# A change to a kernel

A Trainium2 kernel in Tile. Each change is traced through the code before it is run; then its result is given, and at the end why.

## The inputs

From the reference program:

~~~python
kernel_name = 'mk_adaln_ffn_d2_seqx_r8_230b3b'
~~~

The reference program's inputs, by name, type and shape:

~~~text
x: float32 [8, 256, 128]
itok_B_0_2: int32 [8]
itok_B_0_8: int32 [8]
L0_cond_W1: float32 [128, 32]
L0_cond_b1: float32 [32]
L0_cond_v: float32 [32]
L0_ffn_gate_weight: float32 [8, 128]
L0_ffn_w1: float32 [8, 512, 128]
L0_ffn_b1: float32 [8, 512]
L0_ffn_w2: float32 [8, 128, 512]
L0_ffn_b2: float32 [8, 128]
L1_cond_W1: float32 [10, 128, 32]
L1_cond_b1: float32 [10, 32]
L1_cond_W2: float32 [10, 32, 128]
L1_cond_b2: float32 [10, 128]
L1_cond_gamma: float32 [10, 128]
L1_cond_beta: float32 [10, 128]
L1_ffn_gate_w: float32 [128, 8]
L1_ffn_w1: float32 [8, 128, 512]
L1_ffn_b1: float32 [8, 512]
L1_ffn_w2: float32 [8, 512, 128]
L1_ffn_b2: float32 [8, 128]
L1_ffn_gamma: float32 [128]
L1_ffn_beta: float32 [128]
~~~

## The kernel

This version passes the check below. Parts that the changes do not touch are left out, as marked.

~~~python
import itertools
from collections import deque
from contextlib import ExitStack
import concourse.bass as bass
import concourse.tile as tile
from concourse import mybir
from concourse.masks import make_identity
from concourse._compat import with_exitstack
F32 = mybir.dt.float32
I32 = mybir.dt.int32
BF16 = mybir.dt.bfloat16
AF = mybir.ActivationFunctionType
ALU = mybir.AluOpType
AX = mybir.AxisListType
SYNC = mybir.DependencyInfo(mybir.DependencyClass.Sync, mybir.DependencyReason.DATA)
SP, PE, DVE = mybir.EngineType.SP, mybir.EngineType.PE, mybir.EngineType.DVE
ACT, POOL = mybir.EngineType.Activation, mybir.EngineType.Pool
PSUM = bass.MemoryType.PSUM
DRAM = bass.MemoryType.DRAM
B, S, D = 8, 256, 128
P = 128
NT = B * S // P
NG = 4
GT = NT // NG
GN = GT * P
UNITS = [(0, 0, 4), (1, 0, 4), (2, 0, 4), (3, 0, 2), (3, 2, 2)]
NU = len(UNITS)
SLOTS = {2: 17, 3: 21, 4: 39}
E, HC = 8, 4
A = 32
LANE = 64
NL = 10
KTH = 4 * 128 * 6 - 1
NEG = -1.0e30
LN_EPS = 1.0e-5
NSCR = 15
RCAP = NT * P
ROWS = E * RCAP
ROW_BITS = 15
RW = D + 2
NSLOT = SLOTS[NU - 1]
SURE = 36
EARLY = 6
FIRST = 4
CLASSES = 3
SETTLED = max(SLOTS[NU - 2] + E, 4 * EARLY + E - 1)
SETTLED_FIRST = max(SLOTS[NU - 2] + E, 4 * FIRST + E - 1)
PLACED = SURE - 4
LATE = B - EARLY
assert PLACED >= SETTLED and LATE * 2 == GT
NOWHERE = 1 << 20
SEARCH = 16
SEARCH_GAP = 3
CHAIN_GAP = 5
GATES_GAP = 16
DRAIN = 4
LEAD = 5
FORWARD = 3
PRIMED = 3
AHEAD = 2
TOGETHER = 4
C_W1 = 0
C_G0 = C_W1 + A
C_G1 = C_G0 + E
C_B10 = C_G1 + E
C_B20 = C_B10 + E * HC
C_B11 = C_B20 + E
C_B21 = C_B11 + E * HC
C_LG = C_B21 + E
C_LB = C_LG + 1
NCOL = C_LB + 1
XW = D + E + 1
def halves(u):
    g, o, nt = UNITS[u]
    b = (g * GT + o) // 2
    return (b, b + 1) if nt == GT else (b, b)
@with_exitstack
def tile_adaln_ffn_d2(ctx: ExitStack, tc: tile.TileContext, x, ptype, lang, cols, b1v,
                      w10, w20, w11d, w21d, lw1, lw2, lgb, out):
    nc = tc.nc
    xv = x.rearrange("(g b) (p u) d -> g b p u d", b=2, u=2)
    const = ctx.enter_context(tc.tile_pool(name="const", bufs=1))
    first = ctx.enter_context(tc.tile_pool(name="first", bufs=E))
    keep = ctx.enter_context(tc.tile_pool(name="keep", bufs=NG))
    work = ctx.enter_context(tc.tile_pool(name="work", bufs=2))
    small = ctx.enter_context(tc.tile_pool(name="small", bufs=4))
    dram = ctx.enter_context(tc.tile_pool(name="dram", bufs=1, space=DRAM))
    psb = ctx.enter_context(tc.tile_pool(name="psb", bufs=4, space=PSUM))
    psy = ctx.enter_context(tc.tile_pool(name="psy", bufs=2, space=PSUM))
    pss = ctx.enter_context(tc.tile_pool(name="pss", bufs=2, space=PSUM))
    xg, xp = [], []
    for g in range(NG):
        xg.append(keep.tile([P, GT, XW], F32, tag="xg", name=f"xg{g}"))
        xp.append(work.tile([P, 2, S], F32, tag="scr", name=f"xp{g}", bufs=NSCR))
    ptb = const.tile([P, B], I32, name="ptb")
    lgi = const.tile([P, B], I32, name="lgi")
    col = const.tile([P, NCOL], F32, name="col")
    bva = const.tile([A, 2], F32, name="bva")
    ident = const.tile([P, P], F32, name="ident")
    beginning = ExitStack()
    beginning.enter_context(tc.manual_schedule(engines={PE, DVE, ACT, POOL}))
    ones = const.tile([P, P], F32, name="ones")
    nc.vector.memset(ones, 1.0)
    make_identity(nc, ident)
    used = const.tile([P, E], F32, name="used")
    nc.vector.memset(used, 0.0)
    nc.gpsimd.dma_start(out=col, in_=cols)
    nc.gpsimd.dma_start(out=ptb, in_=ptype.partition_broadcast(P))
    for g in range(NG - 1):
        for i, queue in enumerate((nc.sync, nc.scalar)):
            queue.dma_start(out=xp[g][:, i, :], in_=xv[g, i].rearrange("p u d -> p (u d)"))
    nc.sync.dma_start(out=bva, in_=b1v)
    nc.scalar.dma_start(out=xp[NG - 1], in_=xv[NG - 1].rearrange("b p u d -> p b (u d)"))
    nc.sync.dma_start(out=lgi, in_=lang.partition_broadcast(P))
    for g in range(NG):
        for i in range(2):
            nc.sync.dma_start(out=xg[g][:, 2 * i:2 * i + 2, :D], in_=xv[g, i])
    w10s, w20s = [], []
    for e in range(E):
        t = first.tile([P, HC * P], F32, tag="w1", name=f"w10_{e}")
        nc.sync.dma_start(out=t, in_=w10[e])
        w10s.append(t)
        t = first.tile([P, HC, D], F32, tag="w2", name=f"w20_{e}")
        nc.sync.dma_start(out=t, in_=w20[e])
        w20s.append(t)
    for g in range(NG):
        nc.gpsimd.memset(xg[g][:, :, XW - 1:], 1.0)
    of_tile = const.tile([P, 2, 2], F32, name="of_tile")
    nc.gpsimd.memset(of_tile, 1.0)
    for sign, last in ((1, 0), (-1, A - 1)):
        nc.gpsimd.affine_select(out=of_tile, in_=of_tile, pattern=[[-sign * A, 2], [-2 * sign * A, 2]],
                                compare_op=ALU.is_ge, fill=0.0, base=last, channel_multiplier=sign)
    hide = work.tile([P, HC, GN], F32, tag="hT", name="hide")[:, :3, :]
    nc.vector.memset(hide, 0.0)
    for i, (sign, keeps) in enumerate(((-1, ALU.is_ge), (1, ALU.is_ge), (1, ALU.not_equal))):
        nc.gpsimd.affine_select(out=hide[:, i, :], in_=hide[:, i, :],
                                pattern=[[sign, 2], [-sign, 2], [-2 * sign, P]], compare_op=keeps, fill=NEG,
                                base=0, channel_multiplier=2 * sign)
    at_home = const.tile([P, B], F32, name="at_home")
# ... lines 140 to 142 left out
    jrow = const.tile([P, 2], F32, name="jrow")
    nc.gpsimd.iota(jrow, pattern=[[1, 2]], base=0, channel_multiplier=2,
                   allow_small_or_imprecise_dtypes=True)
    ptf = const.tile([P, B], F32, name="ptf")
    nc.gpsimd.tensor_copy(ptf, ptb)
    e0 = const.tile([P, B], F32, name="e0")
    nc.gpsimd.tensor_scalar(e0, ptf, 0.0, None, ALU.is_equal)
    e1 = const.tile([P, B], F32, name="e1")
    nc.gpsimd.tensor_scalar(e1, ptf, 1.0, None, ALU.is_equal)
    kind = const.tile([P, B], I32, name="kind")
# ... lines 153 to 158 left out
    for u, (g, o, nt) in enumerate(UNITS):
        la = const.tile([LANE + A + 1, D + 1], F32, name=f"lw2_{u}")
        las.append(la)
        for i, b in enumerate(halves(u)):
            if nt == GT or not i:
                t = const.tile([P, A], F32, name=f"lw1_{b}")
                nc.sync.dma_start(out=t, in_=lw1[bass.ds(langs[b] * P, P), :])
                lws.append(t)
            nc.sync.dma_start(out=la[i * LANE:i * LANE + A + 1, :], in_=lw2[bass.ds(langs[b] * (A + 1), A + 1), :])
            if nt == GT or not i:
                t = const.tile([P, 2 * D], F32, name=f"lgb_{b}")
                nc.sync.dma_start(out=t, in_=lgb[bass.ds(langs[b], 1), :].rearrange("o w -> (o w)").partition_broadcast(P))
                lgs.append(t)
    logit = const.tile([P, E, NT], F32, name="logit")
    xT, poolT, resid, gd0 = {}, {}, {}, {}
    done = set()
    def scratch(name):
        return work.tile([P, 2, S], F32, tag="scr", name=name, bufs=NSCR)
    front = work.tile([P, HC, GN], F32, tag="hT", name="front").rearrange("p c n -> p (c n)")
# ... lines 178 to 180 left out
    idle = pss.tile([P, GN], F32, tag="sm", name="idle")
    def pass_time(n, weights, rhs):
        for _ in range(n):
            nc.tensor.matmul(idle[:, :rhs.shape[1]], lhsT=weights, rhs=rhs, start=True, stop=True)
    pass_time(6, ones, ones)
    vw = small.tile([P, 2, A], F32, tag="sl", name="vw", bufs=1)
    nc.vector.memset(vw, 0.0)
    bv = const.tile([P, 2], F32, name="bv")
    def turned_tokens(g):
        tp = psb.tile([P, GT, P], F32, tag="big", name=f"xTp{g}")
        for t in range(GT):
            nc.tensor.transpose(tp[:, t, :], xp[g][:, t // 2, t % 2 * P:(t % 2 + 1) * P], ident)
        xT[g] = keep.tile([P, GN], F32, tag="xT", name=f"xT{g}")
        (nc.scalar.copy if g < NG - 1 else nc.vector.tensor_copy)(xT[g], tp.rearrange("p t d -> p (t d)"))
    units, inner, gps = {}, {}, {}
    def products(g):
        units[g] = psb.tile([P, P], F32, tag="big", name=f"units{g}")
        for t in range(GT):
            nc.tensor.matmul(units[g][t * A:(t + 1) * A, :], lhsT=col[:, C_W1:C_W1 + A],
                             rhs=xT[g][:, t * P:(t + 1) * P], start=True, stop=True)
    def bent(g):
        inner[g] = const.tile([P, P], F32, name=f"inner{g}")
        nc.scalar.activation(inner[g], units[g], AF.Tanh, bias=bv[:, 0:1])
    gates_at, gates_of = {}, {}
    def gate_logits(g):
        gates_at[g] = psb.tile([P, P], F32, tag="big", name=f"g0p{g}")
        for t in range(GT):
            nc.tensor.matmul(gates_at[g][t * A:(t + 1) * A, :], lhsT=col[:, C_G0:C_G0 + A],
                             rhs=xT[g][:, t * P:(t + 1) * P], start=True, stop=True)
    def gates_down(g):
        gates_of[g] = work.tile([P, P], F32, tag="gT", name=f"g0s{g}")
        nc.scalar.copy(gates_of[g], gates_at[g])
    def gates_turned(g, space):
        gates_at[g] = space[0].tile([P, GT, A], F32, tag=space[1], name=f"g0t{g}")
        nc.tensor.transpose(gates_at[g].rearrange("p t c -> p (t c)"), gates_of[g], ident)
    def taken(g):
        nc.scalar.copy(xg[g][:, :, D:D + E], gates_at[g][:, :, :E])
    sp = pss.tile([P, S], F32, tag="sm", name="scp")
    def scores(groups):
        for u in range(2):
            for g in groups:
                nc.tensor.matmul(sp[g * A:(g + 1) * A, :].rearrange("b (p u) -> b p u", u=2)[:, :, u],
                                 lhsT=vw[:, u, :], rhs=inner[g], start=True, stop=True)
# ... lines 224 to 227 left out
    bvp = psy.tile([P, 2], F32, tag="y", name="bvp")
# ... lines 229 to 245 left out
    out8 = const.tile([P, 3], F32, name="out8")
    for i, flag in enumerate((e0, e1)):
        own = small.tile([P, B], F32, tag="own", name=f"own{i}", bufs=2)
# ... lines 249 to 252 left out
    cnt = const.tile([P, 2, B], F32, name="cnt")
    def places(jt):
        c1 = small.tile([P, 2], F32, tag="c1", name=f"c1_{jt}")
        nc.vector.tensor_scalar(c1[:, 0:1], jrow[:, jt:jt + 1], float(2 - S), None, ALU.add)
        nc.vector.tensor_scalar(c1[:, 1:2], jrow[:, jt:jt + 1], -1.0, 1.0, ALU.mult, ALU.add)
        nc.vector.tensor_scalar(cnt[:, jt, :], e0, c1[:, 0:1], float(S - 1), ALU.mult, ALU.add)
        nc.vector.scalar_tensor_tensor(cnt[:, jt, :], e1, c1[:, 1:2], cnt[:, jt, :], ALU.mult, ALU.add)
    def table(b):
        return nc.values_load(kind[0:1, b:b + 1], engines=(DVE,), min_val=0, max_val=2,
                              skip_runtime_bounds_check_because="2 - 2 e0 - e1, of flags")
    tables = {0: table(0)}
    places(0)
    slp = psy.tile([P, NG, 2, 2], F32, tag="y", name="slp")
# ... lines 266 to 268 left out
    sl = const.tile([P, NG, 2, 2], F32, name="sl")
# ... lines 270 to 284 left out
    tops = [psb.tile([P, S], F32, tag="big", name="top0"), pss.tile([P, S], F32, tag="sm", name="top1")]
    idle = pss.tile([P, GN], F32, tag="sm", name="idle2")
    for g in range(1, NG):
        pair = psb.tile([P, 2, S], F32, tag="big", name=f"tops{g}")
# ... lines 289 to 298 left out
    def probs(b):
        g, i = b // 2, b % 2
        m = scratch(f"probs{b}")
        at = tables.pop(b) if b in tables else table(b)
        nc.vector.tensor_tensor(m, hide[:, bass.ds(at, 1), :].rearrange("p k (t j) -> p (k t) j", t=2),
                                tops[b].unsqueeze(1).to_broadcast([P, 2, S]), ALU.subtract)
        for lt in range(2):
            nc.scalar.activation(m[:, lt, :], m[:, lt, :], AF.Exp, bias=sl[:, g, lt, i:i + 1])
        masks[b] = m
    pooled = {}
    def pool(b, space):
        m, g, i = masks[b], b // 2, b % 2
        pp = space[0].tile([P, 2, XW], F32, tag=space[1], name=f"poolp{b}")
        for jt in range(2):
            for lt in range(2):
                nc.tensor.matmul(pp[:, jt, :], lhsT=m[:, lt, jt * P:(jt + 1) * P], rhs=xg[g][:, 2 * i + lt, :],
                                 start=(lt == 0), stop=(lt == 1))
        pooled[b] = pp
    def scaled(b):
        pp = pooled[b]
        rs = small.tile([P, 2], F32, tag="rs", name=f"rs{b}")
        nc.vector.tensor_tensor(rs, pp[:, :, XW - 1], cnt[:, :, b], ALU.mult)
        nc.vector.reciprocal(rs, rs)
        pooled[b] = scratch(f"pooled{b}")[:, :, :D]
        nc.vector.tensor_tensor(pooled[b], pp[:, :, :D], rs.unsqueeze(2).to_broadcast([P, 2, D]), ALU.mult)
        nc.vector.tensor_tensor(logit.rearrange("p e t -> p t e")[:, 2 * b:2 * b + 2, :], pp[:, :, D:D + E],
                                rs.unsqueeze(2).to_broadcast([P, 2, E]), ALU.mult)
    def turned(g, space):
        tp = space[0].tile([P, GT, P], F32, tag=space[1], name=f"poolTp{g}")
        for t in range(GT):
            nc.tensor.transpose(tp[:, t, :], pooled[2 * g + t // 2][:, t % 2, :], ident)
        poolT[g] = keep.tile([P, GN], F32, tag="poolT", name=f"poolT{g}")
        nc.vector.tensor_copy(poolT[g], tp.rearrange("p t d -> p (t d)"))
        done.add(("pool", g))
# ... lines 333 to 336 left out
    BIG, Y, SM = (psb, "big"), (psy, "y"), (pss, "sm")
# ... lines 338 to 349 left out
    def poolings():
        pool(7, SM)
        for b in (2, 3, 7):
            scaled(b)
        yield
        yield
        for g in range(1, NG):
            turned(g, SM)
            yield
            yield
    nhalf = const.tile([P, GT], F32, name="nhalf")
    begin = nc.gpsimd.memset(nhalf, -0.5)
    tc.add_manual_dep(begin.ins, apart.ins.name, SYNC, reason="leaves the vector engine its port until then")
    rank = const.tile([P, E], F32, name="rank")
    nc.gpsimd.iota(rank, pattern=[[-1, E]], base=E, channel_multiplier=0,
                   allow_small_or_imprecise_dtypes=True)
    tri = const.tile([P, P], BF16, name="tri")
# ... lines 367 to 369 left out
    one16 = const.tile([P, P], BF16, name="one16")
    nc.gpsimd.memset(one16, 1.0)
    eoff = const.tile([P, E], F32, name="eoff")
    nc.gpsimd.iota(eoff, pattern=[[RCAP, E]], base=0, channel_multiplier=0,
                   allow_small_or_imprecise_dtypes=True)
    dest = const.tile([P, 2, NT], I32, name="dest")
    nc.gpsimd.iota(dest.rearrange("p s (n t) -> p s n t", t=2), pattern=[[1, 2], [4 * P, B], [2, 2]], base=0,
                   channel_multiplier=4)
    full = const.tile([P, NT], F32, name="full")
    nc.gpsimd.iota(full, pattern=[[P, NT]], base=P, channel_multiplier=0,
                   allow_small_or_imprecise_dtypes=True)
    begun = const.tile([P, NT], F32, name="begun")
    nc.gpsimd.iota(begun, pattern=[[P, NT]], base=1, channel_multiplier=0,
                   allow_small_or_imprecise_dtypes=True)
    upto = const.tile([P, E, E], F32, name="upto")
# ... lines 385 to 387 left out
    kth = const.tile([P, NSLOT], F32, name="kth")
    nc.gpsimd.iota(kth, pattern=[[1, NSLOT]], base=0, channel_multiplier=0,
                   allow_small_or_imprecise_dtypes=True)
    empty = work.tile([P, GT, RW], F32, tag="zr", name="empty", bufs=4)
    nc.gpsimd.memset(empty, 0.0)
    steps = const.tile([P, SEARCH + 1, 3], I32, name="steps")
# ... lines 394 to 403 left out
    nowhere = const.tile([P, GT], F32, name="nowhere")
    nc.gpsimd.memset(nowhere, float(NOWHERE))
    has = [const.tile([LANE + A + 1, S], F32, name=f"ha{i}") for i in range(2)]
# ... lines 407 to 410 left out
    b2p = pss.tile([E, P], F32, tag="sm", name="b2p")
    nc.tensor.transpose(b2p, col[:, C_B21:C_B21 + E], ident)
    b2r = const.tile([E, P], F32, name="b2r")
    nc.vector.tensor_copy(b2r, b2p)
    def rows_to_dram(src, n, name):
        tp = pss.tile([P, P], F32, tag="sm", name=f"gTp_{name}")
        nc.tensor.transpose(tp[:n, :], src, ident)
        ts = work.tile([P, P], F32, tag="gT", name=f"gT_{name}")
        nc.vector.tensor_copy(ts[:n, :], tp[:n, :])
        d = dram.tile([n, P], F32, name=f"gd_{name}")
        nc.gpsimd.dma_start(out=d, in_=ts[:n, :])
        return d
    def threshold():
        lflat = logit.rearrange("p e t -> p (e t)")
        def below(values, name):
            n = values.shape[1]
            c = small.tile([P, 3], BF16, tag="kc", name=f"kc_{name}")
            for i in range(n):
                flags = small.tile([P, P], BF16, tag="flags", name=f"fl_{name}_{i}", bufs=2)
                with nc.allow_low_precision("counts up to 128, which bf16 holds exactly"):
                    nc.vector.tensor_scalar(flags, lflat, values[:, i:i + 1], None, ALU.is_lt, ALU.add,
                                            accum_out=c[:, i:i + 1])
            tot = pss.tile([P, 3], F32, tag="sm", name=f"kt_{name}")
            nc.tensor.matmul(tot[:, :n], lhsT=one16, rhs=c[:, :n], start=True, stop=True)
            return tot[:, :n]
        tot = below(steps.bitcast(F32)[:, SEARCH, 0:1], "s")
        found = small.tile([P, 1], I32, tag="found", name="found_s")
        nc.vector.tensor_scalar(found, tot, float(KTH), -1.0, ALU.is_gt, ALU.mult)
        for k, low in enumerate((*range(29, 0, -2), 0)):
            n = 3 if low else 1
            trial = small.tile([P, 3], I32, tag="tr", name=f"tr_{low}")[:, :n]
# ... lines 442 to 445 left out
            ok = small.tile([P, 3], F32, tag="ok", name=f"ok_{low}")[:, :n]
            up = small.tile([P, 1], F32, tag="up", name=f"up_{low}")
            nc.vector.tensor_scalar(ok, tot, float(KTH), None, ALU.is_le, ALU.add, accum_out=up)
            bits = small.tile([P, 1], I32, tag="bits", name=f"bits_{low}")
            nc.vector.tensor_scalar(bits, up, float(1 << low), None, ALU.mult)
            after = small.tile([P, 1], I32, tag="found", name=f"found_{low}")
            nc.vector.tensor_tensor(after, found, bits, ALU.bitwise_xor)
            found = after
        gate = const.tile([P, P], F32, name="gate")
# ... lines 455 to 458 left out
    def tokens_first(src, nt, name):
        tp = pss.tile([P, GT, P], F32, tag="sm", name=name)
        for t in range(nt):
            nc.tensor.transpose(tp[:, t, :], src[:, t * P:(t + 1) * P], ident)
        return tp[:, :nt, :]
    def normed(src, dst, name, wait=0):
        nt = src.shape[1]
        mv = small.tile([P, GT, 2], F32, tag="mv", name=f"mv_{name}")
        for t in range(nt):
            st = small.tile([P, 6], F32, tag="st", name=f"st_{name}_{t}")
# ... lines 469 to 472 left out
        ve = small.tile([P, GT], F32, tag="ve", name=f"ve_{name}")[:, :nt]
        nc.vector.tensor_scalar(ve, mv[:, :nt, 1], LN_EPS, None, ALU.add)
        rstd = small.tile([P, GT], F32, tag="rstd", name=f"rstd_{name}")[:, :nt]
        nc.gpsimd.tensor_tensor(rstd, ve, nhalf[:, :nt], ALU.pow)
        yield
        for _ in range(wait):
# ... lines 479 to 486 left out
    def over_experts(v):
        return v.unsqueeze(2).to_broadcast([P, v.shape[1], E])
    def top_one(v, name):
        nt = v.shape[1]
        mx = small.tile([P, GT], F32, tag="mx", name=f"mx_{name}")[:, :nt]
        nc.vector.tensor_reduce(mx, v, AX.X, ALU.max)
        s = small.tile([P, GT, E], F32, tag="s", name=f"s_{name}")[:, :nt, :]
        nc.vector.tensor_tensor(s, v, over_experts(mx), ALU.is_equal)
        nc.vector.tensor_tensor(s, s, rank.unsqueeze(1).to_broadcast([P, nt, E]), ALU.mult)
        ms = small.tile([P, GT], F32, tag="ms", name=f"ms_{name}")[:, :nt]
        nc.vector.tensor_reduce(ms, s, AX.X, ALU.max)
        oh = small.tile([P, GT, E], F32, tag="oh", name=f"oh_{name}")[:, :nt, :]
        nc.vector.tensor_tensor(oh, s, over_experts(ms), ALU.is_equal)
        return oh, mx
    xs = dram.tile([ROWS + GT * P, RW], F32, name="xs")
    ys = dram.tile([2 * NT * P, D], F32, name="ys")
    last, lists, scatters, tiles = [None], {}, [], []
    holding = const.tile([P, CLASSES - 1, E], F32, name="holding")
    b2d = dram.tile([E, P], F32, name="b2d")
    b2all = const.tile([P, E, D], F32, name="b2all")
    w21 = const.tile([P, E, HC * D], F32, name="w21")
    nc.gpsimd.tensor_copy(empty.bitcast(I32)[:, :, D], nowhere)
    nc.sync.dma_start(out=b2d, in_=b2r)
    for e in range(E):
        nc.sync.dma_start(out=w21[:, e, :], in_=w21d[e].rearrange("p c d -> p (c d)"))
    nc.sync.dma_start(out=b2all.rearrange("p e d -> p (e d)"),
                      in_=b2d.rearrange("e d -> (e d)").partition_broadcast(P))
    for n in range(EARLY, B):
        nc.sync.dma_start(out=ys[n * 4 * P:(n + 1) * 4 * P, :].rearrange("(p t) d -> p t d", t=GT), in_=empty[:, :, :D])
    rows = xs.rearrange("(p m t) c -> p m (t c)", p=P, t=GT)
    nc.sync.dma_start(out=rows, in_=empty.rearrange("p t c -> p (t c)").unsqueeze(1).to_broadcast(list(rows.shape)))
    def cumulated(f, name):
        shape = [P, CLASSES, E, E]
        c3 = small.tile(shape, F32, tag="c3", name=f"c3_{name}", bufs=1)
        nc.vector.tensor_tensor(c3, upto.unsqueeze(1).to_broadcast(shape), f.unsqueeze(2).to_broadcast(shape), ALU.mult)
        cf = small.tile([P, CLASSES, E], F32, tag="cf", name=f"cf_{name}", bufs=2)
        nc.vector.tensor_reduce(cf, c3, AX.X, ALU.add)
        for i in range(1, CLASSES):
            nc.vector.tensor_scalar(cf[:, i, :], cf[:, i, :], cf[:, i - 1, E - 1:], None, ALU.add)
        return cf
    def tiles_of(counts, edges, name, f=None):
        c2 = small.tile([P, E, NT], F32, tag="c2", name=f"c2_{name}", bufs=1)
        nc.vector.tensor_tensor(c2, counts.unsqueeze(2).to_broadcast([P, E, NT]),
                                edges.unsqueeze(1).to_broadcast([P, E, NT]), ALU.is_ge)
        if f is None:
            f = small.tile([P, E], F32, tag="f", name=f"nf_{name}", bufs=2)
        nc.vector.tensor_reduce(f, c2, AX.X, ALU.add)
        return f
    def listed(f, cf, first, k0, k1, name, skip=0):
        n, ne, counted = k1 - k0, CLASSES * E, kth[:, skip:skip + k1 - k0]
        shape = [P, n, ne]
        past = small.tile(shape, F32, tag="past", name=f"past_{name}", bufs=1)
        nc.vector.tensor_tensor(past, counted.unsqueeze(2).to_broadcast(shape),
                                cf.rearrange("p i e -> p (i e)").unsqueeze(1).to_broadcast(shape), ALU.is_ge)
        ek = small.tile([P, n], F32, tag="ek", name=f"ek_{name}", bufs=1)
# ... lines 542 to 544 left out
        step = small.tile([P, ne], F32, tag="step", name=f"step_{name}", bufs=1)
# ... lines 546 to 550 left out
        row = small.tile([P, n], F32, tag="row", name=f"row_{name}", bufs=1)
# ... lines 552 to 558 left out
        rows = const.tile([P, 2, n], I32, name=f"rows_{name}")
# ... lines 560 to 562 left out
    def adapt(u, acc):
        g, o, nt = UNITS[u]
        n, t0 = nt * P, g * GT + o
        batches = range(t0 // 2, (t0 + nt) // 2)
        x2T = work.tile([P, GN], F32, tag="x2T", name=f"x2T{u}")[:, :n]
        nc.vector.tensor_tensor(x2T, acc, xT[g][:, o * P:o * P + n], ALU.add)
        yield
        fp = tokens_first(acc, nt, f"fp{u}")
        x2 = work.tile([P, GT, D], F32, tag="x2", name=f"x2_{u}")[:, :nt, :]
# ... lines 572 to 574 left out
        hp = psb.tile([LANE + A, S], F32, tag="big", name=f"adp{u}")[:, :m]
# ... lines 576 to 582 left out
        dps = [psb.tile([P, 2, D], F32, tag="big", name=f"dp{u}_{i}") for i in range(2)]
# ... lines 584 to 588 left out
        z = work.tile([P, GT, D], F32, tag="xr", name=f"xr{u}")[:, :nt, :]
        for i in range(2):
            part = slice(i * nt // 2, (i + 1) * nt // 2)
            nc.vector.tensor_tensor(z[:, part, :], dps[i][:, :nt // 2, :], x2[:, part, :], ALU.add)
        yield
        last_unit = u == NU - 1
        yield from normed(z, z, f"l{u}", int(last_unit))
        if not last_unit:
            yield
        for i, b in enumerate(batches):
            zb = z[:, 2 * i:2 * i + 2, :]
            nc.vector.tensor_tensor(zb, zb, lgs[b][:, :D].unsqueeze(1).to_broadcast([P, 2, D]), ALU.mult)
            nc.vector.tensor_tensor(zb, zb, lgs[b][:, D:].unsqueeze(1).to_broadcast([P, 2, D]), ALU.add)
            yield
        zr = [work.tile([P, GT, RW], F32, tag="zr", name=f"zr{u}_{s}", bufs=4)[:, :nt, :] for s in range(2)]
        zn = zr[0][:, :, :D]
        yield from normed(z, zn, f"f{u}", 3 * last_unit)
        if nt == GT:
            resid[g] = keep.tile([P, GT, D], F32, tag="xT", name=f"resid{g}")
        elif not o:
            resid[g] = const.tile([P, GT, D], F32, name=f"resid{g}")
        r = resid[g][:, o:o + nt, :]
        nc.gpsimd.tensor_tensor(r, x2, z, ALU.add)
        if not last_unit:
            nc.scalar.copy(zr[1][:, :, :D], zn)
        for s in range(2):
            nc.gpsimd.tensor_copy(zr[s].bitcast(I32)[:, :, D], dest[:, s, t0:t0 + nt])
        for _ in range(CHAIN_GAP if nt == GT else not last_unit):
            yield
        zp = psb.tile([P, GT, P], F32, tag="big", name=f"znp{u}")[:, :nt, :]
        for t in range(nt):
            nc.tensor.transpose(zp[:, t, :], zn[:, t, :], ident)
        if nt == GT:
            zt = keep.tile([P, GN], F32, tag="poolT", name=f"znT{u}")
        else:
            zt = work.tile([P, n], F32, tag="znT", name=f"znT{u}", bufs=1)
        nc.vector.tensor_scalar(zt, zp.rearrange("p t d -> p (t d)"), col[:, C_LG:C_LG + 1],
                                col[:, C_LB:C_LB + 1], ALU.mult, ALU.add)
        yield
        if not last_unit:
            yield
        if nt == GT:
            lq = pss.tile([P, P], F32, tag="sm", name=f"l1q{u}")
            for t in range(nt):
                nc.tensor.matmul(lq[t * A:(t + 1) * A, :], lhsT=col[:, C_G1:C_G1 + A], rhs=zt[:, t * P:(t + 1) * P],
                                 start=True, stop=True)
            ls = work.tile([P, P], F32, tag="gT", name=f"l1s{u}")
            nc.vector.tensor_copy(ls, lq)
            yield
            yield
            lp = pss.tile([P, GT, A], F32, tag="sm", name=f"l1p{u}")
            nc.tensor.transpose(lp.rearrange("p t c -> p (t c)"), ls, ident)
            lp = lp[:, :, :E]
        else:
            lp = pss.tile([P, GT, E], F32, tag="sm", name=f"l1p{u}")[:, :nt, :]
            for t in range(nt):
                nc.tensor.matmul(lp[:, t, :], lhsT=zt[:, t * P:(t + 1) * P], rhs=col[:, C_G1:C_G1 + E],
                                 start=True, stop=True)
        lg = small.tile([P, GT, E], F32, tag="ex", name=f"lg{u}")[:, :nt, :]
        nc.vector.tensor_copy(lg, lp)
        oh1, l1 = top_one(lg, f"p{u}")
        yield
        rest = small.tile([P, GT, E], F32, tag="ex2", name=f"rest{u}")[:, :nt, :]
        nc.vector.scalar_tensor_tensor(rest, oh1, NEG, lg, ALU.mult, ALU.add)
        oh2, l2 = top_one(rest, f"q{u}")
        yield
        th = small.tile([P, GT], F32, tag="den", name=f"th{u}")[:, :nt]
        nc.vector.tensor_tensor(th, l1, l2, ALU.subtract)
        nc.scalar.activation(th, th, AF.Tanh, scale=0.5)
        if last_unit:
            tc.keep_in_program_order(nc.scalar.copy(zr[1][:, :, :D], zn))
        sel = small.tile([P, GT, E], BF16, tag="sel", name=f"sel{u}")[:, :nt, :]
        nc.vector.tensor_tensor(sel, oh1, oh2, ALU.add)
        sofar = small.tile([P, GT + 1, E], BF16, tag="sofar", name=f"sofar{u}", bufs=2)[:, :nt + 1, :]
        if u:
            nc.vector.tensor_copy(sofar[:, 0, :], last[0])
        else:
            nc.vector.memset(sofar[:, 0, :], 0.0)
        for t in range(nt):
            nc.vector.tensor_tensor(sofar[:, t + 1, :], sofar[:, t, :], sel[:, t, :], ALU.add)
        last[0] = sofar[:, nt, :]
        yield
        yield
        kp = pss.tile([P, GT + 1, E], F32, tag="sm", name=f"kp{u}")[:, :nt + 1, :]
        flat = kp.rearrange("p t e -> p (t e)")
        nc.tensor.matmul(flat, lhsT=one16, rhs=sofar.rearrange("p t e -> p (t e)"), start=True, stop=False)
        nc.tensor.matmul(flat[:, :nt * E], lhsT=tri, rhs=sel.rearrange("p t e -> p (t e)"), start=False, stop=True)
        for s in range(2):
            nc.vector.tensor_scalar(zr[s][:, :, D + 1], th, 0.5 - s, 0.5, ALU.mult, ALU.add)
        yield
        at = small.tile([P, GT, E], F32, tag="at", name=f"at_{u}")[:, :nt, :]
        nc.vector.tensor_tensor(at, kp[:, :nt, :], eoff.unsqueeze(1).to_broadcast([P, nt, E]), ALU.add)
        if u in SLOTS:
            counts = small.tile([P, E], F32, tag="counts", name=f"counts{u}", bufs=2)
            nc.vector.tensor_copy(counts, kp[:, nt, :])
        for i, n0 in enumerate((FIRST, EARLY)):
            if t0 + nt == 2 * n0:
                some = small.tile([P, E], F32, tag="some", name=f"some{i}", bufs=1)
                nc.vector.tensor_copy(some, kp[:, nt, :])
                tiles_of(some, begun, f"some{i}", holding[:, i, :])
        for s, oh in enumerate((oh1, oh2)):
            wh = small.tile([P, GT, E], F32, tag="s", name=f"wh{u}_{s}")[:, :nt, :]
            nc.vector.tensor_tensor(wh, oh, at, ALU.mult)
            pos = small.tile([P, GT], I32, tag="pos", name=f"pos{u}_{s}")[:, :nt]
            with nc.allow_low_precision("whole numbers below 2 ** 24"):
                nc.vector.tensor_reduce(pos, wh, AX.X, ALU.add)
            for t in range(nt):
                move = nc.gpsimd.indirect_dma_start(
                    out=xs, out_offset=bass.IndirectOffsetOnAxis(ap=pos[:, t:t + 1], axis=0),
                    in_=zr[s][:, t, :], in_offset=None)
                tc.declare_no_dep(move.ins, group="scattered", reason="no two tokens share a row")
                tc.add_to_no_dep_group("scattered", move.ins)
                scatters.append((u, move.ins.name))
                tc.add_to_no_dep_group(f"scattered {u}", move.ins)
                for v in range(u):
                    if v in SLOTS:
                        tc.declare_no_dep(move.ins, group=f"loads {v}", reason="full tiles get no more rows")
            yield
        if u in SLOTS:
            k0, k1 = SLOTS.get(u - 1, 0), SLOTS[u]
            f = tiles_of(counts, begun if u == NU - 1 else full, str(u))
            at2, f2, new = (small.tile([P, CLASSES, E], F32, tag=t, name=f"{t}{u}", bufs=1) for t in ("at2", "f2", "new"))
            known = [P, CLASSES - 1, E]
            nc.vector.tensor_copy(at2[:, 0, :], used)
            nc.vector.tensor_tensor(at2[:, 1:, :], f.unsqueeze(1).to_broadcast(known), holding, ALU.min)
            nc.vector.tensor_tensor(at2[:, 1:, :], at2[:, 1:, :], used.unsqueeze(1).to_broadcast(known), ALU.max)
            nc.vector.tensor_tensor(f2[:, :CLASSES - 1, :], at2[:, 1:, :], at2[:, :CLASSES - 1, :], ALU.subtract)
            nc.vector.tensor_tensor(f2[:, CLASSES - 1, :], f, at2[:, CLASSES - 1, :], ALU.subtract)
            cf = cumulated(f2, str(u))
            lists[u] = listed(f2, cf, at2, k0, min(k1, SURE), str(u))
            if u == NU - 1:
                total = const.tile([P, 1], I32, name="total")
                nc.vector.tensor_copy(total, cf[:, CLASSES - 1, E - 1:])
                tiles.append(total)
                lists[NU] = listed(f2, cf, at2, SURE, k1, "rest", SURE - k0)
            if u < NU - 1:
                nc.vector.tensor_tensor(new, cf, f2, ALU.subtract)
                nc.vector.tensor_scalar(new, new, -1.0, float(k1 - k0), ALU.mult, ALU.add)
                nc.vector.tensor_scalar(new, new, 0.0, None, ALU.max)
                nc.vector.tensor_tensor(new, new, f2, ALU.min)
                for i in range(CLASSES):
                    nc.vector.tensor_tensor(used, used, new[:, i, :], ALU.add)
    behind = deque()
    waiting = deque()
    def run(key, steps):
        yield from steps
        done.add(key)
    ready = itertools.count(-GATES_GAP)
    gates0 = []
    def pump():
        if gd0:
            n = next(ready)
            if not n:
                gates0.append(gd0[0])
            if waiting and n >= 0 and n % DRAIN == 0:
                waiting.popleft()()
        if behind:
            if next(behind[0], done) is done:
                behind.popleft()
    def finished(key):
        while key not in done:
            pump()
    def layer(name, act, sources, w1s, w2s, cb1, cb2, gates, before, then, early):
        accs, missing = {}, [E] * NU
        def accumulate(u, e, y, bias):
            g, o, nt = UNITS[u]
            n, t0 = nt * P, e * NT + g * GT + o
            gbc = work.tile([P, GN], F32, tag="gbc", name=f"gbc_{name}{u}_{e}", bufs=4)[:, :n]
            nc.sync.dma_start(out=gbc, in_=gates[0][t0:t0 + nt, :].rearrange("t p -> (t p)").partition_broadcast(P))
            begun = u in accs
            if not begun:
                accs[u] = work.tile([P, GN], F32, tag="acc", name=f"acc_{name}{u}", bufs=3)[:, :n]
            part = work.tile([P, GN], F32, tag="part", name=f"part_{name}{u}_{e}")[:, :n] if begun else accs[u]
            if bias is None:
                nc.vector.tensor_tensor(part, y, gbc, ALU.mult)
            else:
                nc.vector.scalar_tensor_tensor(part, y, bias, gbc, ALU.add, ALU.mult)
            if begun:
                nc.vector.tensor_tensor(accs[u], accs[u], part, ALU.add)
            missing[u] -= 1
            if not missing[u]:
                behind.append(run((name, u), then(u, accs[u])))
        def second(u, e, hT):
            nt = UNITS[u][2]
            n = nt * P
            yp = psy.tile([P, GN], F32, tag="y", name=f"yp_{name}{u}_{e}")[:, :n]
            for c in range(HC):
                nc.tensor.matmul(yp, lhsT=w2s[e][:, c, :], rhs=hT[:, c, :], start=(c == 0), stop=(c == HC - 1))
                if nt == GT or c % 2:
                    pump()
            b2 = col[:, cb2 + e:cb2 + e + 1]
            if gates:
# ... lines 781 to 786 left out
        for u, (g, o, nt) in enumerate(UNITS):
            n = nt * P
            finished((before, g))
            for e in range(E):
                hT = work.tile([P, HC, GN], F32, tag="hT", name=f"hT_{name}{u}_{e}")[:, :, :n]
                for c in range(HC):
                    hp = psb.tile([P, GN], F32, tag="big", name=f"hp_{name}{u}_{e}_{c}")[:, :n]
# ... lines 794 to 799 left out
                if due:
                    second(*due.popleft())
                due.append((u, e, hT))
        early()
        second(*due.popleft())
    def listing(k):
        return min(u for u in SLOTS if k < SLOTS[u])
    def slot(k):
        u = listing(k)
        return (lists[NU], k - SURE) if k >= SURE else (lists[u], k - SLOTS.get(u - 1, 0))
    def expert(k, *engines):
        rows, i = slot(k)
        return nc.values_load(rows[0:1, 1, i:i + 1], engines=engines, min_val=0, max_val=E - 1,
                              skip_runtime_bounds_check_because="at most E - 1, a sum of flags")
    weights = {}
    def first_products(k):
        rows, i = slot(k)
        both = nc.values_load(rows[0:1, 0, i:i + 1], engines=(SP,), min_val=0, max_val=((E - 1) << ROW_BITS) + ROWS,
                              skip_runtime_bounds_check_because="at most E - 1, and at most ROWS")
        at = (both & ((1 << ROW_BITS) - 1)).with_bounds(min_val=0, max_val=ROWS)
        ek = (both >> ROW_BITS).with_bounds(min_val=0, max_val=E - 1)
        wt = first.tile([P, HC * P], F32, tag="w1", name=f"wt{k}")
        nc.sync.dma_start(out=wt, in_=w11d.rearrange("e p w -> (e p) w")[bass.ds(ek * P, P), :])
        return at, wt
    def fetch(k):
        u = listing(k)
        for j in range(k, k + FORWARD if k == SLOTS[NU - 2] else k + 1):
            if j not in weights:
                weights[j] = first_products(j)
        at, wt = weights.pop(k)
        xt = work.tile([P, RW], F32, tag="xt", name=f"xt{k}", bufs=LEAD + 2 * AHEAD + 6)
        move = nc.sync.dma_start(out=xt, in_=xs[bass.ds(at, P), :])
        for v, name in scatters if k in (0, *SLOTS.values()) else ():
            if v <= u:
                tc.add_manual_dep(move.ins, name, SYNC, reason="rows of full tiles")
        for v in range(u + 1, NU):
            tc.declare_no_dep(move.ins, group=f"scattered {v}", reason="full tiles get no more rows")
        tc.add_to_no_dep_group(f"loads {u}", move.ins)
        return k, xt, wt
    numbers = {}
    def number(k, engine):
        if (k, engine) not in numbers:
            rows, i = slot(k)
            n = min(TOGETHER, (SLOTS[listing(k)] if k >= SURE else min(SLOTS[listing(k)], SURE)) - k)
            _, some = nc.values_load_multi_w_load_instructions(
                rows[0:1, 1, i:i + n], engines=(engine,), min_val=0, max_val=E - 1,
                skip_runtime_bounds_check_because="at most E - 1, a sum of flags")
            numbers.update(zip([(j, engine) for j in range(k, k + n)], some))
        return numbers[k, engine]
    b1all = col[:, C_B11:C_B11 + E * HC].rearrange("p (e c) -> p e c", e=E)
    def turn(k, xt, wt):
        tp = pss.tile([P, P], F32, tag="sm", name=f"xtp{k}")
        nc.tensor.transpose(tp, xt[:, :D], ident)
        xc = work.tile([P, P], F32, tag="xc", name=f"xc{k}", bufs=AHEAD + 3)
        nc.scalar.activation(xc, tp, AF.Identity, bias=col[:, C_LB:C_LB + 1], scale=col[:, C_LG:C_LG + 1])
        if k >= PLACED:
            home(k, xt)
        return k, xt, wt, xc
    def hidden(k, xt, wt, xc):
        hp = psb.tile([P, HC, P], F32, tag="big", name=f"hps{k}")
        hT = work.tile([P, HC, P], F32, tag="scr", name=f"hs{k}", bufs=NSCR)
        b2 = work.tile([P, GN], F32, tag="gbc", name=f"b2_{k}", bufs=4)[:, :D]
        nc.vector.tensor_tensor(b2, b2all[:, bass.ds(number(k, DVE), 1), :].rearrange("p o d -> p (o d)"),
                                xt[:, D + 1:D + 2].to_broadcast([P, D]), ALU.mult)
        for c in range(HC):
            nc.tensor.matmul(hp[:, c, :], lhsT=wt[:, c * P:(c + 1) * P], rhs=xc, start=True, stop=True)
        for c in range(HC):
            nc.scalar.activation(hT[:, c, :], hp[:, c, :], AF.Gelu, bias=b1all[:, bass.ds(number(k, ACT), 1), c])
        return k, xt, hT, b2
    def output(k, xt, hT, b2):
        ek = expert(k, PE)
        yp = psy.tile([P, D], F32, tag="y", name=f"yps{k}")
        for c in range(HC):
            nc.tensor.matmul(yp, lhsT=hT[:, c, :], rhs=w21[:, bass.ds(ek, 1), c * D:(c + 1) * D],
                             start=(c == 0), stop=(c == HC - 1))
        yt = first.tile([P, HC, D], F32, tag="w2", name=f"yt{k}")[:, 0, :]
        nc.vector.scalar_tensor_tensor(yt, yp, xt[:, D + 1:D + 2], b2, ALU.mult, ALU.add)
        if k >= PLACED:
            return k, yt
        move = nc.gpsimd.indirect_dma_start(
            out=ys, out_offset=bass.IndirectOffsetOnAxis(ap=xt.bitcast(I32)[:, D:D + 1], axis=0),
            in_=yt, in_offset=None, bounds_check=2 * NT * P - 1, oob_is_err=False)
        tc.declare_no_dep(move.ins, group="outputs", reason="no two outputs share a row")
        tc.add_to_no_dep_group("outputs", move.ins)
        for settled, n0, n1 in ((SETTLED_FIRST, 0, FIRST), (SETTLED, FIRST, EARLY)):
            if k >= settled:
                tc.declare_no_dep(move.ins, group=f"settled {n1}", reason="no more outputs for these batches")
            if k == settled - 1:
                for n in range(n0, n1):
                    load(n, slice(0, 2), nc.sync, f"settled {n1}")
    yv = ys.rearrange("(n p t s) d -> n p t (s d)", n=B, t=2, s=2)
    of = out.rearrange("b (p u) d -> b p u d", u=2)
    loaded = deque()
    def load(n, part, queue, group=None):
        y = work.tile([P, 2, 2 * D], F32, tag="scr", name=f"yg{n}_{part.start}", bufs=NSCR)[:, part, :]
        move = queue.dma_start(out=y, in_=yv[n, :, part, :])
        if group:
            tc.add_to_no_dep_group(group, move.ins)
        loaded.append((n, part, y))
    def add():
        n, part, y, o = taken_up()
        nc.vector.tensor_tensor(o, y[:, :, :D], o, ALU.add)
        nc.vector.tensor_tensor(o, o, y[:, :, D:], ALU.add)
        return n, o
    def taken_up():
        n, part, y = loaded.popleft()
        return n, part, y, resid[n // 2][:, n % 2 * 2:n % 2 * 2 + 2, :]
    def store(queue, n, o):
        queue.dma_start(out=of[n], in_=o)
    homes = {}
    def home(k, xt):
        even = small.tile([P, 1], I32, tag="even", name=f"even{k}", bufs=2)
        move = nc.vector.tensor_scalar(even, xt.bitcast(I32)[:, D:D + 1], -2, None, ALU.bitwise_and)
        if k < SURE:
            tc.keep_in_program_order(move)
        at = small.tile([P, 1], F32, tag="atf", name=f"atf{k}", bufs=2)
        nc.vector.tensor_copy(at, even)
        tag, bufs = (("acc", 3), ("part", 2))[k == PLACED]
        homes[k] = work.tile([P, GN], F32, tag=tag, name=f"home{k}", bufs=bufs)
        move = nc.vector.tensor_scalar(homes[k], places[0], at, None, ALU.is_equal)
        if k < SURE:
            tc.keep_in_program_order(move)
    def brought(k, yt, sums, begin, ends=0):
        for i in range(GT):
            nc.tensor.matmul(sums[i // 2][:, i % 2, :], lhsT=homes[k][:, i * P:(i + 1) * P], rhs=yt,
                             start=begin and i % 2 == 0, stop=i // 2 < ends and i % 2 == 1)
    def pairs(name):
        return [psb.tile([P, 2, D], F32, tag="big", name=f"{name}{i}") for i in range(LATE)]
    places = []
    fetched, flipped, hid = deque(), deque(), deque()
    def proceed(ahead, between=lambda: None):
        if len(flipped) > ahead:
            hid.append(hidden(*flipped.popleft()))
        between()
        if len(hid) > ahead:
            output(*hid.popleft())
    def ahead(k):
        if k < SURE:
            finished(("first", listing(k)))
            fetched.append(fetch(k))
    def early():
        for k in range(LEAD + PRIMED):
            ahead(k)
        for _ in range(PRIMED):
            flipped.append(turn(*fetched.popleft()))
    behind.append(run("poolings", poolings()))
    behind.append(run("threshold", threshold()))
    layer("first", AF.Gelu_apprx_tanh, poolT, w10s, w20s, C_B10, C_B20, gates0, "pool", adapt,
          early)
    for _ in range(AHEAD):
        hid.append(hidden(*flipped.popleft()))
    for k in range(PRIMED, SURE):
        ahead(k + LEAD)
        if k == SLOTS[NU - 2]:
            while len(flipped) > 1 or len(hid) > 1:
                proceed(1)
        if k == SETTLED - 1:
            places.append(work.tile([P, GN], F32, tag="part", name="places"))
            tc.keep_in_program_order(nc.gpsimd.iota(
                places[0], pattern=[[4 * P, LATE], [2, 2], [4, P]], base=EARLY * 4 * P, channel_multiplier=0,
                allow_small_or_imprecise_dtypes=True))
            more = nc.values_load(tiles[0][0:1, 0:1], engines=(SP, PE, DVE, ACT, POOL), min_val=0, max_val=NSLOT,
                                  skip_runtime_bounds_check_because="a count of tiles")
        flipped.append(turn(*fetched.popleft()))
        pump()
        proceed(AHEAD, pump)
    while behind:
        pump()
    ending = ExitStack()
    ending.enter_context(tc.manual_schedule(engines={PE, DVE, ACT, POOL, SP}))
    hid.append(hidden(*flipped.popleft()))
    for n in range(EARLY, B):
        load(n, slice(0, 2), nc.sync)
    store(nc.sync, *add())
    placed = [output(*hid.popleft())]
    store(nc.sync, *add())
    placed.append(output(*hid.popleft()))
    hid.append(hidden(*flipped.popleft()))
    late = pairs("late")
    store(nc.sync, *add())
    placed.append(output(*hid.popleft()))
    brought(*placed[0], late, True)
    store(nc.sync, *add())
    placed.append(output(*hid.popleft()))
    for k in range(1, SURE - PLACED):
        brought(*placed[k], late, False, LATE * (k == SURE - PLACED - 1))
    for _ in range(FIRST, EARLY):
        store(nc.sync, *add())
    lasts = [add() for _ in range(LATE)]
    for queue, (n, o), some in zip((nc.sync, nc.scalar), lasts, late):
        nc.vector.tensor_tensor(o, some, o, ALU.add)
        store(queue, n, o)
    with tc.If(more > SURE - SLOTS[NU - 2]):
        rest = pairs("rest")
        for k in range(SURE, NSLOT):
            brought(*output(*hidden(*turn(*fetch(k)))), rest, k == SURE, LATE * (k == NSLOT - 1))
        for (n, o), some in zip(lasts, rest):
            nc.vector.tensor_tensor(o, some, o, ALU.add)
            store(nc.sync, n, o)
    ending.close()
def kernel(**inputs):
    import numpy as _np
    import concourse.bacc as _bacc
    import concourse.tile as _tile
    from concourse import mybir as _mybir
    from concourse.bass_utils import run_bass_kernel_spmd as _run
    i = {k: _np.asarray(v) for k, v in inputs.items()}
    def rows(a):
        return a.reshape(E, HC, P).transpose(2, 0, 1).reshape(P, E * HC)
    cols = _np.concatenate([
        i["L0_cond_W1"], i["L0_ffn_gate_weight"].T, i["L1_ffn_gate_w"],
        rows(i["L0_ffn_b1"]), i["L0_ffn_b2"].T, rows(i["L1_ffn_b1"]), i["L1_ffn_b2"].T,
        i["L1_ffn_gamma"][:, None], i["L1_ffn_beta"][:, None]], axis=1)
    lw2 = _np.zeros((NL, A + 1, D + 1), i["L1_cond_W2"].dtype)
    lw2[:, :A, :D] = i["L1_cond_W2"]
    lw2[:, :A, D] = i["L1_cond_b1"]
    lw2[:, A, :D] = i["L1_cond_b2"]
    arrays = {
        "x": i["x"],
        "ptype": i["itok_B_0_2"],
        "lang": i["itok_B_0_8"],
        "cols": cols,
        "b1v": _np.stack([i["L0_cond_b1"], i["L0_cond_v"]], axis=1),
        "w10": i["L0_ffn_w1"].transpose(0, 2, 1),
        "w20": i["L0_ffn_w2"].transpose(0, 2, 1).reshape(E, HC, P, D).transpose(0, 2, 1, 3),
        "w11": i["L1_ffn_w1"],
        "w21": i["L1_ffn_w2"].reshape(E, HC, P, D).transpose(0, 2, 1, 3),
        "lw1": i["L1_cond_W1"].reshape(NL * D, A),
        "lw2": lw2.reshape(NL * (A + 1), D + 1),
        "lgb": _np.concatenate([i["L1_cond_gamma"], i["L1_cond_beta"]], axis=1),
    }
    nc = _bacc.Bacc("TRN2", target_bir_lowering=False, num_devices=1)
    ins, args = {}, []
    for name, a in arrays.items():
        a = _np.ascontiguousarray(a)
        ins[f"in_{name}_dram"] = a
        args.append(nc.dram_tensor(f"in_{name}_dram", a.shape, _mybir.dt.from_np(a.dtype), kind="ExternalInput").ap())
    args.append(nc.dram_tensor("out_0_dram", (B, S, D), F32, kind="ExternalOutput").ap())
    with _tile.TileContext(nc) as tc:
        tile_adaln_ffn_d2(tc, *args)
    r = _run(nc, [ins], core_ids=[0])
    return r.results[0]["out_0_dram"]
~~~

## The check

Each version is built for the chip and then run in the instruction-level simulator with its race detector on. The run must end, and the outputs must be finite and agree with the reference within bounds. A version can fail by a data race, a semaphore race, a deadlock, NaN or inf, wrong values, a read of memory that it has not written, or a refusal by the build. The simulator fills memory that was never written with NaN and refuses most reads of bytes that still belong to an earlier tile. Tile gives a tile its slot at its first write; tiles of one tag take their slots in the order in which the code first writes them, while other ready work may be reordered; a deadlock over slots is found when the kernel is built.

## Change 1, to the kernel above

~~~diff
--- before.py
+++ after.py
@@ -41,7 +41,7 @@
 NSLOT = SLOTS[NU - 1]
 SURE = 36
 EARLY = 6
-FIRST = 4
+FIRST = 5
 CLASSES = 3
 SETTLED = max(SLOTS[NU - 2] + E, 4 * EARLY + E - 1)
 SETTLED_FIRST = max(SLOTS[NU - 2] + E, 4 * FIRST + E - 1)
@@ -682,9 +682,9 @@
             counts = small.tile([P, E], F32, tag="counts", name=f"counts{u}", bufs=2)
             nc.vector.tensor_copy(counts, kp[:, nt, :])
         for i, n0 in enumerate((FIRST, EARLY)):
-            if t0 + nt == 2 * n0:
+            if t0 < 2 * n0 <= t0 + nt:
                 some = small.tile([P, E], F32, tag="some", name=f"some{i}", bufs=1)
-                nc.vector.tensor_copy(some, kp[:, nt, :])
+                nc.vector.tensor_copy(some, kp[:, 2 * n0 - t0, :])
                 tiles_of(some, begun, f"some{i}", holding[:, i, :])
         for s, oh in enumerate((oh1, oh2)):
             wh = small.tile([P, GT, E], F32, tag="s", name=f"wh{u}_{s}")[:, :nt, :]
@@ -890,8 +890,11 @@
     yv = ys.rearrange("(n p t s) d -> n p t (s d)", n=B, t=2, s=2)
     of = out.rearrange("b (p u) d -> b p u d", u=2)
     loaded = deque()
+    brought_back = []
     def load(n, part, queue, group=None):
-        y = work.tile([P, 2, 2 * D], F32, tag="scr", name=f"yg{n}_{part.start}", bufs=NSCR)[:, part, :]
+        if not brought_back:
+            brought_back.extend(work.tile([P, 2, 2 * D], F32, tag="scr", name=f"yg{m}", bufs=NSCR) for m in range(B))
+        y = brought_back[n][:, part, :]
         move = queue.dma_start(out=y, in_=yv[n, :, part, :])
         if group:
             tc.add_to_no_dep_group(group, move.ins)
@@ -979,7 +982,8 @@
     store(nc.sync, *add())
     placed.append(output(*hid.popleft()))
     brought(*placed[0], late, True)
-    store(nc.sync, *add())
+    for _ in range(FIRST - 3):
+        store(nc.sync, *add())
     placed.append(output(*hid.popleft()))
     for k in range(1, SURE - PLACED):
         brought(*placed[k], late, False, LATE * (k == SURE - PLACED - 1))
~~~

### Trace

1. The hunks, in order.
 - `FIRST` goes from 4 to 5. It feeds `SETTLED_FIRST`, the tuple `(FIRST, EARLY)` in `adapt`, the group bounds in `output`, and two loops at the end.
 - In `adapt`, the condition becomes `t0 < 2 * n0 <= t0 + nt`, and the PSUM read becomes `kp[:, 2 * n0 - t0, :]`. It touches tags "some" and "c2" and the tile `holding`.
 - `load` now creates eight "scr" tiles at its first call and indexes them by `n`.
 - In the ending, one `store(nc.sync, *add())` becomes `FIRST - 3` of them.

2. Constants. `SLOTS[NU - 2]` is `SLOTS[3]` = 21. `SETTLED_FIRST` = max(21 + 8, 20 + 7) = 29; with 4 it was max(29, 23) = 29. `SETTLED` = max(29, 31) = 31, and `PLACED` = 32. The assertion `PLACED >= SETTLED and LATE * 2 == GT` reads 32 >= 31 and 4 == 4. It holds.

3. The condition, unit by unit; (t0, nt) is (0,4), (4,4), (8,4), (12,2), (14,2). For n0 = 5 the bound is 10: only unit 2 has 8 < 10 <= 12. For n0 = 6 the bound is 12: unit 2 has 8 < 12 <= 12, while unit 3 fails 12 < 12. Both halves of `holding` are therefore written once, in unit 2. The first reader is `f.unsqueeze(1)..., holding, ALU.min` under `if u in SLOTS`, first reached at u = 2, later in the same generator. No read comes before the writes.

4. Tags in that loop. "some" has `bufs=1`, and so does "c2". The sequence on the vector engine is copy some0, compare, reduce into `holding[:, 0, :]`, then copy some1, compare, reduce. some0's last reader is the compare before some1's first write, and c2's last reader is the reduce before the next compare. No cycle arises. The new read `kp[:, 2, :]` lies inside shape nt + 1 = 5 entries. It is a vector-engine fp32 PSUM read of [P, 8], which the PSUM page of the Trainium skill allows.

5. What does `kp[:, 2, :]` hold? The first matmul writes `one16` times all five entries of `sofar`. The second adds `tri` times `sel` to entries 0 to nt - 1: `flat[:, :nt * E]`. Entry 4 is thus a pure total, the same on all partitions. Entry 2 is the total before token tile 10 plus a per-partition count within tile 10. The suspicion: is the count for five batches wrong?

6. Following the values. The `tri` fill is among the left-out lines. `at` is `kp` plus `eoff`, whose base is 0, and it is used directly as a row number, so the count must exclude the token itself. If it counts lower partitions, partition 0 adds zero and entry 2 there is exactly the five-batch total. All later steps (`tiles_of`, `at2`, `f2`, `cumulated`, `used`, the printed part of `listed`) are vector operations along the free dimension, with no crossing of partitions. The consumers read partition 0: `rows[0:1, 1, i:i + 1]`, `rows[0:1, 1, i:i + n]`, `rows[0:1, 0, i:i + 1]`, `tiles[0][0:1, 0:1]`. Other partitions hold differing but finite numbers that these reads never take.

7. If `tri` counted higher partitions instead, partition 0 would add up to one token tile of rows, at most 256, or two more tiles of 128. The class could then hold at most 22 + 7 = 29 tiles. It would be an overcount, never an undercount, and step 8 tests it too.

8. Is every output of batches 0 to 4 written by slots below 29? A batch gives 512 rows, four tiles. Five batches begin at most 20 + 7 = 27 tiles, and class 0 leads each list. Slots 0 to 16 come from tiles full after unit 2, slots 17 to 20 from tiles full after unit 3, and slots 21 onward from all begun tiles.
 - If the full class-0 tiles run out in either of the first two lists, the class-0 tiles left over are non-full at that time: at most one per expert, so 8. They fit in slots up to 28.
 - If all 21 slots are class 0, 27 - 21 = 6 remain (8 under step 7's other reading). They also end by slot 28.
 `used` stays a prefix per expert, because class-0 tiles precede class-1 tiles within each expert and full tiles are a prefix too. The early fetches remain restricted to full tiles by `ALU.min` with `f`. The bound of 29 holds.

9. Dependencies in `output`. At k = 28, after the scatter of slot 28, loads n = 0 to 4 are issued in group "settled 5". They are ordered after scatters 0 to 28. Scatters 29, 30 and 31 declare no dependence on that group; by step 8 they write no row of batches 0 to 4. At k = 30 batch 5 is loaded in group "settled 6", after scatters up to 30; scatter 31 alone is exempt. Six batches begin at most 24 + 7 = 31 tiles, slots 0 to 30. From k = 32 on `output` returns before the scatter. Batches 6 and 7 load in the ending with no group, so they wait for all scatters. Batch 4's load moved from k = 30 to 28, and step 8 covers that.

10. Tiles made early in `load`. The first call, for n = 0, makes yg0 to yg7. A slot is taken at the first write, so yg5 takes none until its DMA at k = 30, and yg6 and yg7 none until the ending. Write order is yg0..yg4, a few `hs`, yg5, more `hs`, yg6, yg7. The generator passes `tag="scr"`, an explicit name and `bufs=NSCR`, so nothing depends on the variable name. Every one of the eight is written: 0-4, 5, and `range(EARLY, B)` = 6, 7. All `part` arguments are `slice(0, 2)`, so the whole tile is written before `add` reads it.

11. Slots of "scr": 15. When the last yg is written, eight yg tiles may be live, with about three or four `hs` tiles because `AHEAD` is 2. That is at most 12. The `xp`, `probs` and `pooled` tiles have had their last readers by the end of the first layer. In `tc.If`, slots 36 to 38 use one `hs` at a time, after all adds. No slot deadlock. SBUF does not grow, as tag and size are the same.

12. Queue order at k = 28. The five loads sit on SP and wait for scatter 28. That scatter depends on weights and rows fetched by earlier SP entries (`LEAD` = 5 ahead), not on later ones. Four loads waited there before; the fifth has the same wait. No cycle.

13. The ending's counts. `loaded` receives 0, 1, 2, 3, 4, 5, 6, 7. Three single stores take 0, 1, 2; the new loop of 2 takes 3 and 4; `range(FIRST, EARLY)` takes 5; `lasts` takes 6 and 7. That makes eight, and the deque ends empty. `lasts` pairs with `late`, whose homes start at `base=EARLY * 4 * P`, batch 6: matched. Batch 4 uses `resid[2][:, 0:2, :]`, written in unit 2.

14. The added add/store pair under manual order. Its neighbours on the vector engine are the add of batch 3 and then the `scalar_tensor_tensor` of slot 35. Add 4 waits only for the batch 4 load, ordered after scatter 28, all issued earlier. The store on SP waits for that add; the SP entries behind it are further stores and the block's later fetches, none of which that add needs. Nothing circular.

15. Weighing. No fault was met. The riskiest new access is the read of `kp[:, 2 * n0 - t0, :]`, which carries the `tri` term. It is closed by the partition-0 reads such as `rows[0:1, 0, i:i + 1]`, and by the bound max(21 + 8, 27) = 29 for the earlier batch 4 load. The left-out `tri` and `listed` lines leave a small remainder of doubt. The forecast is that the version passes.

Verdict before the run: it passes the check (chance of passing: 88 in 100).

### Result

The version passed the check. It also gave the right result on a Trainium2 chip.

## Why change 1 passed

A near version read memory that it had not written, or went out of bounds:

~~~text
RuntimeError: Attempt to read data for sbuf tensor holding_609 (id: 124) accessed memory that's partially uninitialized
~~~

From that version to this one:

~~~diff
--- before.py
+++ after.py
@@ -683,7 +683,7 @@
             nc.vector.tensor_copy(counts, kp[:, nt, :])
         for i, n0 in enumerate((FIRST, EARLY)):
-            if t0 + nt == 2 * n0:
+            if t0 < 2 * n0 <= t0 + nt:
                 some = small.tile([P, E], F32, tag="some", name=f"some{i}", bufs=1)
-                nc.vector.tensor_copy(some, kp[:, nt, :])
+                nc.vector.tensor_copy(some, kp[:, 2 * n0 - t0, :])
                 tiles_of(some, begun, f"some{i}", holding[:, i, :])
         for s, oh in enumerate((oh1, oh2)):
~~~

The easiest place to break is the first half of `holding`. With `FIRST = 5` its count is due after ten token tiles, but units end at 4, 8, 12, 14 and 16. The near version's test `t0 + nt == 2 * n0` meets 12 for `EARLY` and never 10. So `holding[:, 0, :]` is never written, and the first read, `f.unsqueeze(1).to_broadcast(known), holding, ALU.min` at u = 2, stops on "partially uninitialized". The message names the tile, and the code gives the missing half. With `FIRST` at 4 the same test had met 8, unit 1's end.

Here `t0 < 2 * n0 <= t0 + nt` is true in unit 2 for both bounds, ahead of that read. The count comes from `kp[:, 2 * n0 - t0, :]`, entry 2. That entry also carries the `tri` product, so it is the clean five-batch total only where `tri` adds nothing. The list is read at partition 0 (`rows[0:1, 0, i:i + 1]`), and `at` serves as a zero-based row number, which makes the product zero there if `tri` counts lower partitions.

The rule is the code's own: both halves written before the first `ALU.min`. Five batches then begin at most 27 tiles, and `SETTLED_FIRST` stays max(29, 27) = 29, so loading batch 4 after slot 28 is sound.

The trace in hindsight. The forecast was right. Step 3 decided it: it finds both halves of `holding` written in unit 2, ahead of the reader, which is exactly what the near version lacked. Steps 5, 6 and 8 close the value risk, and steps 9 and 13 the moved load and the store counts. Step 6 rested on the left-out `tri` fill and partly on the left-out lines of `listed`. The passing result agrees with the reading that partition 0 holds the right count, though step 7's overcount would also have passed, so the result does not tell the two apart. Step 11's claim that tag "scr" has slots enough is borne out: the build found no deadlock. The trace named no fault.

To carry over. When a constant that an equality test compares with loop boundaries is changed, list the boundaries and check that some pass still meets it, so the tile written under the test is filled before its first read. If the replacement reads a mid-unit entry, check which partitions hold the clean total and which are read later.
